# A change to a kernel

A Trainium2 kernel in raw Bass. Each change is traced through the code before it is run; then its result is given, and at the end why.

## The inputs

From the reference program:

~~~python
kernel_name = 'mk_adj_ffn_d2_adj_r2_3fa361'
~~~

The reference program's inputs, by name, type and shape:

~~~text
x: float32 [4096, 128]
adj: int32 [4096, 4096]
L0_gnn_inlayer2: float32 [4096, 128]
L0_gnn_W: float32 [128, 128]
L0_gnn_b: float32 [128]
L0_gnn_w1: float32 [128]
L0_gnn_b1: float32 [1]
L0_gnn_w2: float32 [128]
L0_gnn_b2: float32 [1]
L0_ffn_sW1: float32 [128, 128]
L0_ffn_sb1: float32 [128]
L0_ffn_sW2: float32 [128, 128]
L0_ffn_sb2: float32 [128]
L0_ffn_sW3: float32 [128, 128]
L0_ffn_sb3: float32 [128]
L0_ffn_eW1: float32 [4, 128, 128]
L0_ffn_eb1: float32 [4, 128]
L0_ffn_eW2: float32 [4, 128, 64]
L0_ffn_eb2: float32 [4, 64]
L0_ffn_eW3: float32 [4, 64, 128]
L0_ffn_eb3: float32 [4, 128]
L0_ffn_gW: float32 [128, 4]
L0_ffn_gb: float32 [4]
L1_gnn_Wq: float32 [128, 128]
L1_gnn_Wk: float32 [128, 128]
L1_gnn_Wv: float32 [128, 128]
L1_gnn_weightr: float32 [128, 128]
L1_gnn_weightd: float32 [128, 128]
L1_gnn_bias: float32 [128]
L1_ffn_hl_w: float32 [4, 32, 128]
L1_ffn_hl_b: float32 [4, 32]
L1_ffn_wq: float32 [4, 4, 32, 32]
L1_ffn_wk: float32 [4, 32, 32]
L1_ffn_wv: float32 [4, 32, 32]
L1_ffn_gate_w: float32 [4, 4, 128]
L1_ffn_gate_b: float32 [4, 4]
L1_ffn_ln_g: float32 [32]
L1_ffn_ln_b: float32 [32]
L1_ffn_fc1_w: float32 [32, 32]
L1_ffn_fc1_b: float32 [32]
L1_ffn_fc2_w: float32 [32, 32]
L1_ffn_fc2_b: float32 [32]
L1_ffn_fnorm_g: float32 [32]
L1_ffn_fnorm_b: float32 [32]
L1_ffn_fgate_w: float32 [4, 128]
~~~

## The kernel

This version passes the check below. Parts that the changes do not touch are left out, as marked.

~~~python
from contextlib import ExitStack
import concourse.bass as bass
from concourse import mybir
ALU = mybir.AluOpType
ACT = mybir.ActivationFunctionType
AX = mybir.AxisListType
F32 = mybir.dt.float32
BF16 = mybir.dt.bfloat16
F16 = mybir.dt.float16
I32 = mybir.dt.int32
P = 128
N = 4096
D = 128
NT = N // P
CT = 4
CW = CT * P
NC = N // CW
# ... lines 18 to 25 left out
class Count:
    def __init__(self, sem, per=0, credit=0):
        self.sem, self.per, self.credit = sem, per, credit
    def after(self, turn, k):
        return turn * self.per + (self.credit + k)
class Chain:
    def __init__(self, eng, sem, turn=0, per=0):
        self.eng, self.sem, self.base, self.k, self.per = eng, sem, turn * per, 0, per
    def link(self, ins):
        self.k += 1
        ins.then_inc(self.sem, 1)
        self.eng.wait_ge(self.sem, self.base + self.k)
class Core:
    def __init__(self, nc, ctx):
        self.nc, self.ctx = nc, ctx
        self.X = self.sb(ctx, "X", [P, NT, D], F32)
        self.ident = self.sb(ctx, "ident", [P, P], F32)
        self.identb = self.sb(ctx, "identb", [P, P], BF16)
        self.negbig = self.sb(ctx, "negbig", [P, P], BF16)
        self.ones = self.sb(ctx, "ones", [P, P], F32)
    def sb(self, ctx, name, shape, dt):
        return ctx.enter_context(self.nc.sbuf_tensor(name, shape, dt))
    def ps(self, ctx, name, shape, dt=F32):
        return ctx.enter_context(self.nc.psum_tensor(name, shape, dt))
    def sem(self, name):
        return self.ctx.enter_context(self.nc.semaphore(name))
# ... lines 52 to 56 left out
        def _(sp):
            sp.dma_start(k.X[:], x.rearrange("(t p) f -> p t f", p=P)).then_inc(x_in, 16)
            sp.wait_ge(x_in, 16)
        @block.gpsimd
        def _(pool):
            pool.memset(k.ones[:], 1.0).then_inc(made, 1)
            for m in (k.ident, k.identb, k.negbig):
                pool.memset(m[:], 0.0).then_inc(zeroed, 1)
            pool.wait_ge(zeroed, 3)
            for m, fill in ((k.ident, 1.0), (k.identb, 1.0), (k.negbig, -BIG)):
                pool.affine_select(out=m[:], in_=m[:], compare_op=ALU.not_equal, fill=fill, base=0,
                                   pattern=[[-1, P]], channel_multiplier=1).then_inc(made, 1)
def stage_layernorm(k, tag, Y, YT=None):
# ... lines 70 to 74 left out
        pt = k.ps(ctx, f"{tag}_pt", [P, 2, CW])
        stats, steps, var_in, std_out = (k.sem(f"{tag}_stats"), k.sem(f"{tag}_steps"), k.sem(f"{tag}_var"),
                                         k.sem(f"{tag}_std"))
# ... lines 78 to 103 left out
            def _(act):
                act.wait_ge(var_in, 1)
                nc.scalar.activation(std, var, ACT.Sqrt).then_inc(std_out, 1)
                if YT is not None:
                    for c in range(NC):
                        act.wait_ge(turned, c + 1)
                        nc.scalar.activation(YT[:, c * CW:(c + 1) * CW], pt[:, c % 2], ACT.Copy).then_inc(moved, 1)
            if YT is not None:
                @block.tensor
                def _(pe):
                    for c in range(NC):
                        pe.wait_ge(y_done, (c + 1) * CT)
                        if c >= 2:
                            pe.wait_ge(moved, c - 1)
                        for t in range(CT):
                            mm = nc.tensor.matmul(pt[:, c % 2, t * P:(t + 1) * P], Y[:, c * CT + t, :],
                                                  k.ident[:], start=(t == 0), stop=True, skip_group_check=True)
                        mm.then_inc(turned, 1)
def stage_gat_vectors(k, g, a):
    nc = k.nc
    with ExitStack() as ctx:
# ... lines 125 to 127 left out
        cols = k.sb(ctx, "gat_cols", [P, 5], F32)
# ... lines 129 to 134 left out
        loaded, steps, prod = k.sem("gatv_loaded"), k.sem("gatv_steps"), k.sem("gatv_A_done")
        f_done, rows, moved, summed = k.sem("gatv_f"), k.sem("gatv_rows"), k.sem("gatv_moved"), k.sem("gatv_sum")
        sv_done, filled = k.sem("gatv_sv"), k.sem("gatv_filled")
        with nc.Block() as block:
            @block.sync
            def _(sp):
                sp.dma_start(W[:], a["W"]).then_inc(loaded, 16)
                for i, v in enumerate((a["w1"], a["w2"], a["b"])):
                    sp.dma_start(cols[:, i:i + 1], v.rearrange("(p o) -> p o", o=1)).then_inc(loaded, 16)
                for i, v in enumerate((a["b1"], a["b2"])):
                    sp.dma_start(cols[:, 3 + i:4 + i], v.rearrange("(o p) -> o p", o=1).broadcast_to([P, 1])).then_inc(loaded, 16)
                sp.dma_start(in2[:], a["inlayer2"].rearrange("(t p) f -> p t f", p=P)).then_inc(loaded, 16)
            @block.gpsimd
            def _(pool):
                pool.memset(g.row0[:], 0.0).then_inc(filled, 1)
                pool.wait_ge(filled, 1)
                pool.memset(g.row0[0:1, :], 1.0).then_inc(filled, 1)
                pool.memset(g.V[:, :, D:D + 1], 1.0).then_inc(filled, 1)
# ... lines 153 to 178 left out
            def _(act):
                for i, dst in enumerate((g.f1row, g.f2row)):
                    for c in range(NC):
                        n = i * NC + c
                        act.wait_ge(rows, n + 1)
                        nc.scalar.activation(dst[:, c * CW:(c + 1) * CW], pF[:, n % 2], ACT.Copy).then_inc(moved, 1)
            @block.vector
            def _(dve):
# ... lines 187 to 191 left out
                for i in range(2):
# ... lines 193 to 195 left out
                    dve.tensor_scalar(g.fcol[:, i], g.fcol[:, i], kap[:, i:i + 1], None, ALU.add).then_inc(f_done, 1)
# ... lines 197 to 199 left out
                dve.wait_ge(summed, 1)
                dve.tensor_copy(g.sumV[:], pS[:]).then_inc(sv_done, 1)
def stage_gat(k, g, adj):
    nc = k.nc
    QW = N // 4
    QN = 4 * CT
    AS = 4
    TS = 2
# ... lines 208 to 234 stand in the diff
        summed = Count(k.sem("gat_added"), NT, TS)
        probs = Count(k.sem("gat_probs_done"), NT, LS)
# ... lines 237 to 242 stand in the diff
                with sp.Fori(0, NC) as c:
                    for q in range(QN):
                        t, w, s = q // 4, q % 4, q % AS
                        sp.wait_ge(converted.sem, converted.after(c, q + 1 - AS))
                        sp.dma_start(A[:, s], adj[bass.ds((c * CT + t) * P, P), w * QW:(w + 1) * QW]).then_inc(adj_in[s], 16)
            @block.vector
            def _(dve):
                dve.sem_inc(converted.sem, AS)
# ... lines 251 to 268 stand in the diff
                    ch.link(dve.tensor_scalar(F, F, FLOOR, None, ALU.max))
                    ch.link(dve.tensor_tensor(z, F, g.fcol[:, 0, bass.ds(c * CT, CT)], ALU.add))
                    ch.link(dve.tensor_scalar(M, z, SLOPE, None, ALU.mult))
# ... lines 272 to 315 stand in the diff
                        if j + 1 < NT:
                            logit(j + 1)
                        act.wait_ge(summed.sem, summed.after(c, j + 1))
# ... lines 319 to 373 stand in the diff
        self.fcol = k.sb(ctx, "gat_fcol", [P, 2, NT], F32)
        self.f1row = k.sb(ctx, "gat_f1row", [P, N], F32)
        self.f2row = k.sb(ctx, "gat_f2row", [P, N], BF16)
# ... lines 377 to 403 stand in the diff
            def _(sp):
                sp.dma_start(out.rearrange("(t p) f -> p t f", p=P), k.X[:]).then_inc(stored, 16)
                sp.wait_ge(stored, 16)
def emit_softmax4(dve, chain, lg, tmp, exp_in, exp_out, turn=0):
    def wide(a):
        return a.unsqueeze(2).broadcast_to([P, NT, 4])
# ... lines 410 to 415 left out
def stage_moe(k, a, Y, YT):
    nc = k.nc
    U = 1 + N_EXP
    with ExitStack() as ctx:
# ... lines 420 to 439 left out
        loaded, steps, gated = k.sem("moe_loaded"), k.sem("moe_steps"), k.sem("moe_gated")
# ... lines 441 to 475 left out
            def _(pool):
                pool.memset(H2[:], 1.0).then_inc(ones_ok, 1)
# ... lines 478 to 583 left out
def stage_graph_attention(k, a):
    nc = k.nc
    H, DH = G_HEADS, G_DH
    QW = N // 4
    QN = 4 * CT
    AS = 2
    PSL = 4
    LAG = 3
    U = H * NT
    KB = DH + 32
    with ExitStack() as outer:
# ... lines 595 to 598 left out
        V = k.sb(outer, "ga_V", [P, NT, H, 2 * DH + 1], F16)
        sumV = k.sb(outer, "ga_sumV", [1, H, DH + 1], F32)
        We = k.sb(outer, "ga_We", [DH + 1, 2, H, D + 1], F32)
        We2 = k.sb(outer, "ga_We2", [P, 2, H, D + 1], F32)
        bias = k.sb(outer, "ga_bias", [P, D], F32)
# ... lines 604 to 636 left out
                def _(pool):
                    for n, (tile, value) in enumerate((
                            (one16[:], 1.0), (V[:, :, :, 2 * DH:2 * DH + 1], 1.0), (qB[DH:KB], 0.0), (kB[DH:KB], 0.0),
                            (kB[DH:DH + 2], 1.0), (We2[:, :, :, D:D + 1], 0.0), (We[0:DH, :, :, D:D + 1], 0.0),
                            (We[DH:DH + 1, :, :, 0:D], 0.0), (We[DH:DH + 1, :, :, D:D + 1], 1.0))):
                        pool.memset(tile, value).then_inc(filled, 1)
                        pool.wait_ge(filled, n + 1)
# ... lines 644 to 697 left out
        with ExitStack() as ctx:
# ... lines 699 to 725 left out
            AHEAD = RING - 3
# ... lines 727 to 765 left out
            with nc.Block() as block:
                @block.sync
                def _(sp):
                    with sp.Fori(0, NC) as c:
                        for q in range(QN):
                            t, w, s = q // 4, q % 4, q % AS
                            sp.wait_ge(converted.sem, converted.after(c, q + 1 - AS))
                            sp.dma_start(A[:, s], a["adj"][bass.ds((c * CT + t) * P, P), w * QW:(w + 1) * QW]).then_inc(adj_in[s], 16)
                @block.gpsimd
                def _(pool):
                    pool.memset(ident16[:], 0.0).then_inc(made, 1)
                    pool.wait_ge(made, 1)
                    pool.affine_select(out=ident16[:], in_=ident16[:], compare_op=ALU.not_equal, fill=1.0, base=0,
                                       pattern=[[-1, P]], channel_multiplier=1).then_inc(made, 1)
# ... lines 780 to 784 left out
                    def convert(c, q, par):
                        t, w, s = q // 4, q % 4, q % AS
                        dve.wait_ge(adj_in[s], 16 * (c * (QN // AS) + (q // AS + 1)))
                        dve.tensor_scalar(NM[:, par, t, w * QW:(w + 1) * QW], A[:, s], 0.0, None,
                                          ALU.is_le).then_inc(converted.sem, 1)
# ... lines 790 to 872 left out
                def _(pe):
# ... lines 874 to 911 left out
                    def scores(c, u, par):
# ... lines 913 to 919 left out
                        dst = pt[:, u % 2].unsqueeze(1)
# ... lines 921 to 928 left out
                    def values(c, u):
# ... lines 930 to 934 left out
                        nc.tensor.matmul(poA[:], V[:, j, h, 0:2 * DH], Ph[:, u % PSL], start=(j == 0), stop=(j == NT - 1),
                                         skip_group_check=True)
                        nc.tensor.matmul(poB[:], V[:, j, h, DH:2 * DH + 1], Pl[:, u % PSL], start=(j == 0), stop=False,
                                         skip_group_check=True)
                        nc.tensor.matmul(poB[DH:DH + 1], V[:, j, h, 2 * DH:2 * DH + 1], Ph[:, u % PSL], start=False,
                                         stop=False, skip_group_check=True).then_inc(used.sem, 1)
                    def chunk(c, ring, par):
                        for what, i in chunk_plan(ring):
# ... lines 943 to 948 left out
                            elif what == "lone":
                                if i == 0:
                                    pe.wait_ge(reduced.sem, reduced.after(c, 1))
                                nc.tensor.matmul(poB[:], sumV[:, i], lone[:], start=False, stop=True,
                                                 skip_group_check=True).then_inc(out_done.sem, 1)
# ... lines 954 to 961 left out
def stage_self_attention(k, a, ctx_out):
    nc = k.nc
    H, E, DH = F_HEADS, F_EXP, F_DH
    MR = 3 * DH
    KR = MR + 1
    SCALE = float(DH) ** 0.5
    VW = DH + 1
    AW = DH + N_EXP
    G = H * E
    QW = 2 * CW
    NW = N // QW
    PSL = 4
    LAG = 2
    SX, MIX = ctx_out
    parts = nc.dram_tensor("sa_parts", (2, H * DH, N), F16).ap()
    seen = nc.dram_tensor("sa_seen", (H * DH, N), BF16).ap()
    with ExitStack() as outer:
        V = k.sb(outer, "sa_V", [P, NT, H, VW], F32)
        causA = k.sb(outer, "sa_causA", [P, P], BF16)
# ... lines 981 to 986 stand in the diff
            HL = k.sb(ctx, "sa_HL", [P, P], F32)
            hb = k.sb(ctx, "sa_hb", [P, 1], F32)
            Wv = k.sb(ctx, "sa_Wv", [P, P], F32)
            W = k.sb(ctx, "sa_W", [MR, H, 1 + E, MR], F32)
            YT = k.sb(ctx, "sa_YT", [P, N], F32)
            with ExitStack() as inner:
                Y = k.sb(inner, "sa_Y", [P, NT, D], F32)
# ... lines 994 to 1001 left out
            loaded, filled, late = k.sem("sap_loaded"), k.sem("sap_filled"), k.sem("sap_late")
            proj, biased, split = k.sem("sap_proj"), k.sem("sap_biased"), k.sem("sap_split")
            his, wsplit, stored, seen_at = k.sem("sap_his"), k.sem("sap_wsplit"), k.sem("sap_stored"), k.sem("sap_seen")
            turned, xmoved, vals, vmoved = k.sem("sap_turned"), k.sem("sap_xmoved"), k.sem("sap_vals"), k.sem("sap_vmoved")
            with nc.Block() as block:
                @block.sync
                def _(sp):
# ... lines 1009 to 1013 left out
                    sp.dma_start(gb[:], a["gate_b"].rearrange("h e -> (h e)").rearrange("(o n) -> o n", o=1)
                                 .broadcast_to([P, H * E]).rearrange("p (h e) -> p h e", h=H)).then_inc(late, 16)
# ... lines 1016 to 1024 left out
                def _(pool):
                    for m in (causA, causT, ident16):
                        pool.memset(m[:], 0.0).then_inc(filled, 1)
                    pool.memset(V[:, :, :, DH:VW], 1.0).then_inc(filled, 1)
                    pool.wait_ge(filled, 4)
                    pool.affine_select(out=causA[:], in_=causA[:], compare_op=ALU.is_ge, fill=-BIG, base=0,
                                       pattern=[[-1, P]], channel_multiplier=1).then_inc(filled, 1)
                    pool.affine_select(out=causT[:], in_=causT[:], compare_op=ALU.is_ge, fill=-BIG, base=-P,
# ... lines 1033 to 1038 stand in the diff
                    for c in range(NC):
                        if c >= 2:
                            pe.wait_ge(biased, c - 1)
                        nc.tensor.matmul(pp[:, c % 2], HL[:], YT[:, c * CW:(c + 1) * CW], start=True, stop=True).then_inc(proj, 1)
                    for c in range(NC):
                        pe.wait_ge(biased, c + 1)
# ... lines 1045 to 1052 left out
                def _(act):
                    act.wait_ge(loaded, 48)
                    for c in range(NC):
                        act.wait_ge(proj, c + 1)
                        nc.scalar.activation(sxT[:, c * CW:(c + 1) * CW], pp[:, c % 2], ACT.Identity, bias=hb[:]).then_inc(biased, 1)
                    for c in range(NC):
                        act.wait_ge(biased, c + 1)
                        nc.scalar.activation(hiT[:, c * CW:(c + 1) * CW], sxT[:, c * CW:(c + 1) * CW], ACT.Copy).then_inc(his, 1)
                @block.vector
                def _(dve):
# ... lines 1063 to 1067 left out
                    for c in range(NC):
                        dve.wait_ge(turned, c + 1)
                        dve.tensor_copy(SX[:, c * CT:(c + 1) * CT], px[:, c % 2]).then_inc(xmoved, 1)
                        dve.wait_ge(vals, c + 1)
                        dve.tensor_copy(V[:, c * CT:(c + 1) * CT, :, 0:DH],
                                        pv[:, c % 2].rearrange("p t (h d) -> p t h d", h=H)).then_inc(vmoved, 1)
                        cols = slice(c * CW, (c + 1) * CW)
                        dve.wait_ge(his, c + 1)
                        dve.tensor_tensor(loT[:, cols], sxT[:, cols], hiT[:, cols], ALU.subtract).then_inc(split, 1)
                        dve.tensor_scalar(npT[:, cols], sxT[:, cols], 0.0, None, ALU.not_equal).then_inc(seen_at, 1)
# ... lines 1078 to 1085 stand in the diff
            Pr = k.sb(ctx, "sa_probs", [P, PSL, CW], F32)
# ... lines 1087 to 1093 stand in the diff
            pm = k.ps(ctx, "sa_pm", [P, 2, QW])
            pt = k.ps(ctx, "sa_pt", [P, 2, CW])
            po = k.ps(ctx, "sa_po", [P, CW])
# ... lines 1097 to 1103 left out
            def ring_plan():
                plan = mixed_in(2, 0, pieces(3))
# ... lines 1106 to 1117 left out
            RING = len(ring)
            AHEAD = RING - ahead_from
# ... lines 1120 to 1129 left out
            scored = Count(k.sem("sa_scored"), RING, AHEAD)
            reduced = Count(k.sem("sa_reduced"), RING, 2 + AHEAD)
# ... lines 1132 to 1136 left out
            probs = Count(k.sem("sa_probs_done"), T0[NC], 2)
            used = Count(k.sem("sa_used"), T0[NC], PSL)
            summed_out = Count(k.sem("sa_summed_out"), NC, 1)
            values_in = Count(k.sem("sa_values_in"), 1)
            mixed = Count(k.sem("sa_mixed"), 2 * E, 2 * E)
# ... lines 1142 to 1148 stand in the diff
                    for j in range(TU[c]):
                        u = T0[c] + j
                        plan += [(u, "scores", c, j), (u + LAG + 0.2, "values", c, j)]
                    end = T0[c + 1] - 1 + LAG
                    plan += [(end + 0.25, "sums_out", c), (end + 1.3, "by_token", c), (end + 2.2, "results", c)]
                    if c == NC - 1:
                        plan[-2:] = [(end + 0.9, "by_token", c), (end + 0.95, "results", c)]
                step = (T0[NC] + 1.0) / RING
# ... lines 1157 to 1168 left out
            plan = turn_plan()
            ahead_plan = [("ring", i) for i in range(ahead_from, RING)]
            def piece(c, r):
                per = c // 2 + 1
                t, w = r // per, r % per
                end = (c * CT + t + 1) * P
                return t, w, w * QW, min(end, (w + 1) * QW)
# ... lines 1176 to 1179 left out
            with nc.Block() as block:
                @block.sync
                def _(sp):
                    def load(head, par):
                        rows_ = bass.ds(head * DH, DH)
                        for i, part in enumerate((0, 0, 1)):
# ... lines 1186 to 1192 stand in the diff
                            g = 2 * m + par
                            sp.wait_ge(scored.sem, scored.after(g, PROJ - AHEAD))
                            sp.wait_ge(zout.sem, zout.after(g, 0))
                            load(((g + 1) % G) // E, 1 - par)
# ... lines 1197 to 1206 stand in the diff
                        for e in range(E):
                            w = lg[:, :, e:e + 1].broadcast_to([P, NT, DH])
                            pool.tensor_tensor(tmp[:, min(e, 1)], ATT[:, e, :, 0:DH], w, ALU.mult).then_inc(mixed.sem, 1)
                            pool.wait_ge(mixed.sem, mixed.after(n, e + 1))
                            if 0 < e < E - 1:
                                ch.link(pool.tensor_tensor(tmp[:, 0], tmp[:, 0], tmp[:, 1], ALU.add))
                        out = MIX[:, :, bass.ds(n * DH, DH)]
                        pool.tensor_tensor(out, tmp[:, 0], tmp[:, 1], ALU.add).then_inc(mixed.sem, E)
                        pool.wait_ge(mixed.sem, mixed.after(n, 2 * E))
                @block.tensor
                def _(pe):
                    pe.sem_inc(used.sem, PSL)
                    pe.sem_inc(zin.sem, 1)
# ... lines 1220 to 1227 left out
                    def maxima(i, par):
# ... lines 1229 to 1232 left out
                        for o in range(a0, a1, CW):
                            o1 = min(a1, o + CW)
                            diag = last and o1 == a1
                            mm = nc.tensor.matmul(pm[:, i % 2, o - a0:o1 - a0], q, KS[0:MR, par, o:o1], start=True, stop=not diag,
                                                  skip_group_check=True)
# ... lines 1238 to 1241 left out
                    def row(g, i):
                        n = row_count(i)
                        pe.wait_ge(mcol.sem, mcol.after(g, 3 * (n - 1)))
                        for t in range(CT):
                            mm = nc.tensor.matmul(pm[0:1, i % 2, t * P:(t + 1) * P], mh[:, n % 2, t:t + 1], ident16[:],
                                                  start=(t == 0), stop=True, skip_group_check=True)
                        mm.then_inc(scored.sem, 1)
# ... lines 1249 to 1258 left out
                    def values(g, c, j):
# ... lines 1260 to 1267 left out
                        mm.then_inc(used.sem, 1)
                    def scores(g, c, j, par):
                        u = T0[c] + j
                        o = first_query(c, j)
                        pe.wait_ge(probs.sem, probs.after(g, u + 1 - 2))
                        if j == 0:
                            done = [i for i in rows if ring[i][1] == c][0]
                            pe.wait_ge(reduced.sem, reduced.after(g, done + 1 - (RING if done >= ahead_from else 0)))
# ... lines 1276 to 1279 left out
                        if diag:
                            d = (j - c * CT) * P
                            mm = nc.tensor.matmul(pt[:, u % 2, o:d + P], k.identb[:], causT[:, P - (d - o):2 * P],
                                                  start=False, stop=True, skip_group_check=True)
                        mm.then_inc(trans.sem, 1)
                    def by_token(g, c):
                        pe.wait_ge(summed_out.sem, summed_out.after(g, c + 1))
                        pe.wait_ge(zout.sem, zout.after(g, c))
                        for t in range(CT):
# ... lines 1289 to 1295 stand in the diff
                        pe.get_value_cache().nocache = True
                        with pe.Fori(0, E // 2) as m:
                            pe.get_value_cache().nocache = True
                            for par in range(2):
                                g = pe.snap(n * E + m * 2 + par)
                                g_next = pe.snap((n * E + m * 2 + par + 1) % G)
# ... lines 1302 to 1313 left out
                def _(act):
                    act.sem_inc(probs.sem, 2)
                    def high(g, i, par):
                        s, w = ring[i][1:]
                        act.wait_ge(scored.sem, scored.after(g, i + 1))
                        dst = (QS if s else KS)[0:MR, 1 - par, w * QW:(w + 1) * QW]
# ... lines 1320 to 1342 left out
                def _(dve):
# ... lines 1344 to 1347 left out
                    def low(g, i, par):
                        s, w = ring[i][1:]
                        cols = slice(w * QW, (w + 1) * QW)
# ... lines 1351 to 1359 left out
                    def use_ring(g, i, par):
                        what, c, r = ring[i]
# ... lines 1362 to 1426 left out
def stage_feed_forward(k, a, SX, MIX):
# ... lines 1428 to 1432 left out
    with ExitStack() as ctx:
# ... lines 1434 to 1446 left out
        pt = k.ps(ctx, "ff_pt", [P, 2, CW])
# ... lines 1448 to 1450 left out
        loaded, steps, std_in, std_out = k.sem("ff_loaded"), k.sem("ff_steps"), k.sem("ff_std_in"), k.sem("ff_std_out")
        centred, squared, scaled, gained = k.sem("ff_centred"), k.sem("ff_squared"), k.sem("ff_scaled"), k.sem("ff_gained")
        normed, turned, tmoved = k.sem("ff_normed"), k.sem("ff_turned"), k.sem("ff_tmoved")
        hid, relued, masked, outp, omoved = (k.sem("ff_hid"), k.sem("ff_relued"), k.sem("ff_masked"), k.sem("ff_out"),
                                             k.sem("ff_omoved"))
        logits, e_in, e_out, added = k.sem("ff_logits"), k.sem("ff_exp_in"), k.sem("ff_exp_out"), k.sem("ff_added")
# ... lines 1457 to 1461 left out
        with nc.Block() as block:
            @block.sync
            def _(sp):
                for i, name in enumerate(("ln_g", "ln_b", "fnorm_g", "fnorm_b")):
                    sp.dma_start(ln[:, i], a[name].rearrange("(o n) -> o n", o=1).broadcast_to([P, F_DH])).then_inc(loaded, 16)
                sp.dma_start(b2[:], a["fc2_b"].rearrange("(o n) -> o n", o=1).broadcast_to([P, F_DH])).then_inc(loaded, 16)
                sp.dma_start(W1[:], a["fc1B"]).then_inc(loaded, 16)
                sp.dma_start(W2[:], a["fc2B"]).then_inc(loaded, 16)
                sp.dma_start(b1[:], a["fc1b"]).then_inc(loaded, 16)
                sp.dma_start(fg[:], a["fgate_wT"]).then_inc(loaded, 16)
            @block.gpsimd
            def _(pool):
                pool.wait_ge(loaded, 16 * 9)
                for n, X_ in enumerate((FN, FN)):
                    for q in range(QP):
                        pool.wait_ge(scaled, n * QP + q + 1)
                        pool.tensor_tensor(part(X_, q), part(X_, q), ln[:, 2 * n:2 * n + 1].broadcast_to([P, QG, F_DH]),
                                           ALU.mult).then_inc(gained, 1)
# ... lines 1480 to 1544 left out
            def _(dve):
# ... lines 1546 to 1572 left out
                for c in range(NC + 1):
                    if c < NC:
                        cols = slice(c * CW, (c + 1) * CW)
                        dve.wait_ge(relued, c + 1)
                        dve.scalar_tensor_tensor(out=H1[:, cols], in0=FT[:, cols], scalar=0.0, in1=H1[:, cols],
                                                 op0=ALU.not_equal, op1=ALU.mult).then_inc(masked, 1)
                    if c >= 1:
# ... lines 1580 to 1582 left out
                        dve.tensor_tensor(v(B[:, i * CT:(i + 1) * CT]), v(pz[:, i % 2]),
                                          b2[:].unsqueeze(1).unsqueeze(1).broadcast_to([P, CT, F_HEADS, F_DH]),
                                          ALU.add).then_inc(omoved, 1)
# ... lines 1586 to 1589 left out
                dve.wait_ge(logits, 1)
                ch.link(dve.tensor_copy(lg[:], pg[:]))
                emit_softmax4(dve, ch, lg[:], sm[:], e_in, e_out)
                gate = lg[:].rearrange("p t h -> p (t h)")
                for q in range(QP):
# ... lines 1595 to 1600 stand in the diff
    r = {"x": get["x"], "adj": get["adj"]}
    for n in ("inlayer2", "W", "b", "w1", "b1", "w2", "b2"):
        r[n] = get["L0_gnn_" + n]
# ... lines 1604 to 1652 left out
~~~

## The check

Each version is built for the chip and then run in the instruction-level simulator with its race detector on. The run must end, and the outputs must be finite and agree with the reference within bounds. A version can fail by a data race, a semaphore race, a deadlock, NaN or inf, wrong values, a read of memory that it has not written, or a refusal by the build. The simulator fills memory that was never written with NaN and refuses most reads of bytes that still belong to an earlier tile.

## Change 1, to the kernel above

~~~diff
--- before.py
+++ after.py
@@ -208,27 +208,29 @@
     LS = 4
     PSL = 4
     LAG = 2
+    RING = QN + 2
     with ExitStack() as ctx:
         A = k.sb(ctx, "gat_adj", [P, AS, QW], I32)
         NM = k.sb(ctx, "gat_nm", [P, 2, CT, N], BF16)
         L = k.sb(ctx, "gat_logits", [P, LS, CW], F32)
         Pr = k.sb(ctx, "gat_probs", [P, PSL, CW], F32)
-        f1c = k.sb(ctx, "gat_f1c", [P, CW], F32)
+        f1c = k.sb(ctx, "gat_f1c", [P, 2, CW], F32)
         mx = k.sb(ctx, "gat_mx", [P, CT, 4], F32)
         m4 = k.sb(ctx, "gat_m4", [P, 4, CT], F32)
         ecol = k.sb(ctx, "gat_ecol", [P, CT], F32)
-        erow = k.sb(ctx, "gat_erow", [1, CW], F32)
-        Mrow = k.sb(ctx, "gat_Mrow", [P, CW], BF16)
+        erow = k.sb(ctx, "gat_erow", [1, 2, CW], F32)
+        Mrow = k.sb(ctx, "gat_Mrow", [P, 2, CW], BF16)
         rd = k.sb(ctx, "gat_rd", [P, CT], F32)
         pm = k.ps(ctx, "gat_pm", [P, 2, QW])
         pt = k.ps(ctx, "gat_pt", [P, TS, CW])
         po = k.ps(ctx, "gat_po", [P, CT, 2 * P])
         adj_in = [k.sem(f"gat_adj_in{s}") for s in range(AS)]
         converted = Count(k.sem("gat_converted"), QN, AS)
-        biased = Count(k.sem("gat_biased"), QN + 2)
-        reduced = Count(k.sem("gat_reduced"), QN + 2, 2)
+        biased = Count(k.sem("gat_biased"), RING)
+        reduced = Count(k.sem("gat_reduced"), RING, 2)
         mcol = Count(k.sem("gat_mcol"), 1)
         steps = k.sem("gat_steps")
+        rsteps = k.sem("gat_rsteps")
         f1_here = Count(k.sem("gat_f1_here"), 1)
         masked = Count(k.sem("gat_masked"), NT)
         logits = Count(k.sem("gat_logits_done"), NT)
@@ -237,6 +239,17 @@
         used = Count(k.sem("gat_probs_used"), NT, PSL)
         out_done = Count(k.sem("gat_out"), 1)
         out_moved = Count(k.sem("gat_out_moved"), CT, CT)
+        def chunk_plan(prepare):
+            plan = []
+            for j in range(NT):
+                plan += [(j, "mask", j), (j + LAG + 0.2, "values", j)]
+            plan += [(NT - 1 + LAG + 0.3, "finish", 0)]
+            if prepare:
+                step = (NT - 2.0) / RING
+                for q in range(QN):
+                    plan += [((q + 0.1) * step, "convert", q), ((q + 1.0) * step, "piece", q)]
+                plan += [(NT - 1.5, "row", 0), (NT - 0.5, "row", 1)]
+            return [p[1:] for p in sorted(plan, key=lambda p: p[0])]
         with nc.Block() as block:
             @block.sync
             def _(sp):
@@ -251,18 +264,17 @@
                 dve.sem_inc(reduced.sem, 2)
                 dve.sem_inc(summed.sem, TS)
                 dve.sem_inc(out_moved.sem, CT)
-                def convert(c, q):
+                def convert(c, q, par):
                     t, w, s = q // 4, q % 4, q % AS
-                    dve.wait_ge(adj_in[s], 16 * (c * (QN // AS) + q // AS + 1))
-                    dve.tensor_scalar(NM[:, bass.ds(c % 2, 1), t, w * QW:(w + 1) * QW], A[:, s:s + 1], 0.0, None,
-                                      ALU.is_le).then_inc(converted.sem, 1)
-                def chunk(c, convert_next):
-                    ch = Chain(dve, steps, c, 9)
-                    for q in range(QN):
-                        dve.wait_ge(biased.sem, biased.after(c, q + 1))
-                        dve.tensor_reduce(mx[:, q // 4, q % 4:q % 4 + 1], pm[:, q % 2], AX.X, ALU.max).then_inc(reduced.sem, 1)
+                    dve.wait_ge(adj_in[s], 16 * (c * (QN // AS) + (q // AS + 1)))
+                    dve.tensor_scalar(NM[:, par, t, w * QW:(w + 1) * QW], A[:, s], 0.0, None, ALU.is_le).then_inc(converted.sem, 1)
+                def piece(c, q):
+                    dve.wait_ge(biased.sem, biased.after(c, q + 1))
+                    dve.tensor_reduce(mx[:, q // 4, q % 4:q % 4 + 1], pm[:, q % 2], AX.X, ALU.max).then_inc(reduced.sem, 1)
+                    if q < QN - 1:
+                        return
+                    ch = Chain(dve, steps, c, 6)
                     dve.wait_ge(reduced.sem, reduced.after(c, QN))
-                    dve.tensor_copy(f1c[:].unsqueeze(1), g.f1row[:, bass.ds(c * CW, CW)].unsqueeze(1)).then_inc(f1_here.sem, 1)
                     F, z, M, Mn = (m4[:, i] for i in range(4))
                     ch.link(dve.tensor_reduce(F, mx[:], AX.X, ALU.max))
                     ch.link(dve.tensor_scalar(ecol[:], F, -BIG / 2, None, ALU.is_lt))
@@ -272,44 +284,58 @@
                     ch.link(dve.tensor_tensor(M, M, z, ALU.max))
                     dve.scalar_tensor_tensor(out=Mn, in0=g.fcol[:, 0, bass.ds(c * CT, CT)], scalar=SLOPE, in1=M,
                                              op0=ALU.mult, op1=ALU.subtract).then_inc(mcol.sem, 1)
-                    dve.wait_ge(biased.sem, biased.after(c, QN + 1))
-                    dve.tensor_copy(Mrow[:], pm[:, 0, 0:CW]).then_inc(reduced.sem, 1)
-                    dve.wait_ge(biased.sem, biased.after(c, QN + 2))
-                    ch.link(dve.tensor_copy(erow[:], pm[0:1, 1, 0:CW]))
-                    ch.link(dve.tensor_copy(k.lone[:, bass.ds(c * CT, CT)], ecol[:]))
-                    dve.sem_inc(reduced.sem, 1)
-                    for j in range(NT):
-                        s = j % TS
-                        dve.wait_ge(masked.sem, masked.after(c, j + 1))
-                        dve.wait_ge(logits.sem, logits.after(c, j + 1))
-                        dve.tensor_tensor(L[:, j % LS], pt[:, s], L[:, j % LS], ALU.add).then_inc(summed.sem, 1)
-                        if convert_next and j % 2 == 1:
-                            convert(c + 1, j // 2)
-                    dve.wait_ge(out_done.sem, out_done.after(c, 1))
-                    dve.reciprocal(rd[:], po[:, :, D]).then_inc(steps, 1)
-                    return ch
-                def finish(c):
-                    dve.wait_ge(steps, (c + 1) * 9)
-                    for t in range(CT):
-                        xt = k.X[:, bass.ds(c * CT + t, 1), :]
-                        dve.scalar_tensor_tensor(out=xt, in0=po[:, t:t + 1, 0:D], scalar=rd[:, t:t + 1], in1=xt,
-                                                 op0=ALU.mult, op1=ALU.add).then_inc(out_moved.sem, 1)
+                def row(c, i, par):
+                    s = (QN + i) % 2
+                    dve.wait_ge(biased.sem, biased.after(c, QN + i + 1))
+                    if i == 0:
+                        dve.tensor_copy(Mrow[:, par], pm[:, s, 0:CW]).then_inc(reduced.sem, 1)
+                        return
+                    dve.tensor_copy(erow[:, par], pm[0:1, s, 0:CW]).then_inc(reduced.sem, 1)
+                    dve.tensor_scalar(k.lone[:, bass.ds(c * CT, CT)], ecol[:], 1.0, None, ALU.mult).then_inc(rsteps, 1)
+                    dve.tensor_scalar(f1c[:, par:par + 1], g.f1row[:, bass.ds(c * CW, CW)].unsqueeze(1), 1.0, None,
+                                      ALU.mult).then_inc(f1_here.sem, 1)
+                    dve.wait_ge(rsteps, 2 * c + 1)
+                def chunk(c, par, prepare):
+                    for what, i in chunk_plan(prepare):
+                        if what == "mask":
+                            s = i % TS
+                            dve.wait_ge(masked.sem, masked.after(c, i + 1))
+                            dve.wait_ge(logits.sem, logits.after(c, i + 1))
+                            dve.tensor_tensor(L[:, i % LS], pt[:, s], L[:, i % LS], ALU.add).then_inc(summed.sem, 1)
+                        elif what == "convert":
+                            convert(c + 1, i, 1 - par)
+                        elif what == "piece":
+                            piece(c + 1, i)
+                        elif what == "row":
+                            row(c + 1, i, 1 - par)
+                        elif what == "finish":
+                            dve.wait_ge(out_done.sem, out_done.after(c, 1))
+                            dve.reciprocal(rd[:], po[:, :, D]).then_inc(rsteps, 1)
+                            dve.wait_ge(rsteps, 2 * c + (3 if prepare else 2))
+                            for t in range(CT):
+                                xt = k.X[:, bass.ds(c * CT + t, 1), :]
+                                dve.scalar_tensor_tensor(out=xt, in0=po[:, t:t + 1, 0:D], scalar=rd[:, t:t + 1], in1=xt,
+                                                         op0=ALU.mult, op1=ALU.add).then_inc(out_moved.sem, 1)
                 for q in range(QN):
-                    convert(0, q)
-                with dve.Fori(0, NC - 1) as c:
-                    chunk(c, True)
-                    finish(c)
-                chunk(NC - 1, False)
-                finish(NC - 1)
+                    convert(0, q, 0)
+                    piece(0, q)
+                for i in range(2):
+                    row(0, i, 0)
+                with dve.Fori(0, NC // 2 - 1) as m:
+                    dve.get_value_cache().nocache = True
+                    for par in range(2):
+                        chunk(dve.snap(2 * m + par), par, True)
+                chunk(NC - 2, 0, True)
+                chunk(NC - 1, 1, False)
             @block.scalar
             def _(act):
                 act.sem_inc(probs.sem, LS)
-                with act.Fori(0, NC) as c:
+                def chunk(c, par):
                     def logit(j):
                         act.wait_ge(probs.sem, probs.after(c, j + 1 - LS))
                         if j == 0:
                             act.wait_ge(f1_here.sem, f1_here.after(c, 1))
-                        nc.scalar.activation(L[:, j % LS], f1c[:], ACT.Relu, bias=g.f2s[:, 1, j:j + 1],
+                        nc.scalar.activation(L[:, j % LS], f1c[:, par], ACT.Relu, bias=g.f2s[:, 1, j:j + 1],
                                              scale=1 - SLOPE).then_inc(logits.sem, 1)
                     logit(0)
                     for j in range(NT):
@@ -319,55 +345,78 @@
                         act.wait_ge(used.sem, used.after(c, j + 1 - PSL))
                         nc.scalar.activation(Pr[:, j % PSL], L[:, j % LS], ACT.Exp,
                                              bias=g.f2s[:, 0, j:j + 1]).then_inc(probs.sem, 1)
+                with act.Fori(0, NC // 2) as m:
+                    act.get_value_cache().nocache = True
+                    for par in range(2):
+                        chunk(act.snap(2 * m + par), par)
             @block.tensor
             def _(pe):
                 pe.sem_inc(used.sem, PSL)
-                with pe.Fori(0, NC) as c:
-                    par = c % 2
-                    for q in range(QN):
-                        t, w = q // 4, q % 4
-                        pe.wait_ge(converted.sem, converted.after(c, q + 1))
-                        pe.wait_ge(reduced.sem, reduced.after(c, q + 1 - 2))
-                        for h in range(2):
-                            o = w * QW + h * CW
-                            dst = pm[:, q % 2, h * CW:(h + 1) * CW]
-                            nc.tensor.matmul(dst, k.negbig[:], NM[:, bass.ds(par, 1), t, o:o + CW], start=True, stop=False)
-                            mm = nc.tensor.matmul(dst, g.row0[:], g.f2row[:, o:o + CW], start=False, stop=True)
-                        mm.then_inc(biased.sem, 1)
+                def piece(c, q, par):
+                    t, w = q // 4, q % 4
+                    pe.wait_ge(converted.sem, converted.after(c, q + 1))
+                    pe.wait_ge(reduced.sem, reduced.after(c, q + 1 - 2))
+                    for h in range(2):
+                        o = w * QW + h * CW
+                        dst = pm[:, q % 2, h * CW:(h + 1) * CW]
+                        nc.tensor.matmul(dst, k.negbig[:], NM[:, par, t, o:o + CW], start=True, stop=False)
+                        mm = nc.tensor.matmul(dst, g.row0[:], g.f2row[:, o:o + CW], start=False, stop=True)
+                    mm.then_inc(biased.sem, 1)
+                def row(c, i):
+                    s = (QN + i) % 2
                     pe.wait_ge(mcol.sem, mcol.after(c, 1))
-                    pe.wait_ge(reduced.sem, reduced.after(c, QN))
+                    pe.wait_ge(reduced.sem, reduced.after(c, QN + i + 1 - 2))
                     for t in range(CT):
-                        mm = nc.tensor.matmul(pm[:, 0, t * P:(t + 1) * P], m4[:, 3, t:t + 1].broadcast_to([P, P]),
-                                              k.ident[:], start=(t == 0), stop=True, skip_group_check=True)
+                        cols = slice(t * P, (t + 1) * P)
+                        if i == 0:
+                            mm = nc.tensor.matmul(pm[:, s, cols], m4[:, 3, t:t + 1].broadcast_to([P, P]), k.ident[:],
+                                                  start=(t == 0), stop=True, skip_group_check=True)
+                        else:
+                            mm = nc.tensor.matmul(pm[0:1, s, cols], ecol[:, t:t + 1], k.ident[:], start=(t == 0), stop=True,
+                                                  skip_group_check=True)
                     mm.then_inc(biased.sem, 1)
+                def mask(c, j, par):
+                    pe.wait_ge(summed.sem, summed.after(c, j + 1 - TS))
+                    if j == 0:
+                        pe.wait_ge(reduced.sem, reduced.after(c, RING))
+                    nc.tensor.matmul(pt[:, j % TS], g.row0[:], Mrow[:, par], start=True, stop=False, skip_group_check=True)
                     for t in range(CT):
-                        mm = nc.tensor.matmul(pm[0:1, 1, t * P:(t + 1) * P], ecol[:, t:t + 1],
-                                              k.ident[:], start=(t == 0), stop=True, skip_group_check=True)
-                    mm.then_inc(biased.sem, 1)
-                    pe.wait_ge(reduced.sem, reduced.after(c, QN + 2))
-                    for j in range(NT + LAG):
-                        if j < NT:
-                            pe.wait_ge(summed.sem, summed.after(c, j + 1 - TS))
-                            nc.tensor.matmul(pt[:, j % TS], g.row0[:], Mrow[:], start=True, stop=False, skip_group_check=True)
+                        mm = nc.tensor.matmul(pt[:, j % TS, t * P:(t + 1) * P], NM[:, par, t, j * P:(j + 1) * P], k.negbig[:],
+                                              start=False, stop=(t == CT - 1), skip_group_check=True)
+                    mm.then_inc(masked.sem, 1)
+                def values(c, i):
+                    pe.wait_ge(probs.sem, probs.after(c, i + 1))
+                    if i == 0:
+                        pe.wait_ge(out_moved.sem, out_moved.after(c, 0))
+                    for t in range(CT):
+                        mm = nc.tensor.matmul(po[:, t, 0:D + 1], Pr[:, i % PSL, t * P:(t + 1) * P], g.V[:, i, :],
+                                              start=(i == 0 and t % 2 == 0), stop=False, skip_group_check=True)
+                    mm.then_inc(used.sem, 1)
+                def chunk(c, par, prepare):
+                    for what, i in chunk_plan(prepare):
+                        if what == "mask":
+                            mask(c, i, par)
+                        elif what == "values":
+                            values(c, i)
+                        elif what == "piece":
+                            piece(c + 1, i, 1 - par)
+                        elif what == "row":
+                            row(c + 1, i)
+                        elif what == "finish":
                             for t in range(CT):
-                                mm = nc.tensor.matmul(pt[:, j % TS, t * P:(t + 1) * P],
-                                                      NM[:, bass.ds(par, 1), t, j * P:(j + 1) * P], k.negbig[:],
-                                                      start=False, stop=(t == CT - 1), skip_group_check=True)
-                            mm.then_inc(masked.sem, 1)
-                        i = j - LAG
-                        if i < 0:
-                            continue
-                        pe.wait_ge(probs.sem, probs.after(c, i + 1))
-                        if i == 0:
-                            pe.wait_ge(out_moved.sem, out_moved.after(c, 0))
-                        for t in range(CT):
-                            mm = nc.tensor.matmul(po[:, t, 0:D + 1], Pr[:, i % PSL, t * P:(t + 1) * P], g.V[:, i, :],
-                                                  start=(i == 0 and t % 2 == 0), stop=False, skip_group_check=True)
-                        mm.then_inc(used.sem, 1)
-                    for t in range(CT):
-                        mm = nc.tensor.matmul(po[:, t, 0:D + 1], erow[0:1, t * P:(t + 1) * P], g.sumV[0:1, :],
-                                              start=False, stop=True, skip_group_check=True)
-                    mm.then_inc(out_done.sem, 1)
+                                mm = nc.tensor.matmul(po[:, t, 0:D + 1], erow[0:1, par, t * P:(t + 1) * P], g.sumV[0:1, :],
+                                                      start=False, stop=True, skip_group_check=True)
+                            mm.then_inc(out_done.sem, 1)
+                for q in range(QN):
+                    piece(0, q, 0)
+                for i in range(2):
+                    row(0, i)
+                with pe.Fori(0, NC // 2 - 1) as m:
+                    pe.get_value_cache().nocache = True
+                    for par in range(2):
+                        chunk(pe.snap(2 * m + par), par, True)
+                chunk(NC - 2, 0, True)
+                chunk(NC - 1, 1, False)
 class Gat:
     def __init__(self, k, ctx):
         self.V = k.sb(ctx, "gat_V", [P, NT, D + 1], F32)
@@ -377,27 +426,25 @@
         self.row0 = k.sb(ctx, "gat_row0", [P, P], BF16)
         self.sumV = k.sb(ctx, "gat_sumV", [P, D + 1], F32)
         self.f2s = k.sb(ctx, "gat_f2s", [P, 2, NT], F32)
-def build(nc, a, out):
+def build(nc, a, out, upto=99, since=1):
     with ExitStack() as top:
         k = Core(nc, top)
         k.lone = k.sb(top, "lone", [P, NT], BF16)
+        if since > 1:
+            with nc.Block() as block:
+                @block.gpsimd
+                def _(pool):
+                    pool.memset(k.lone[:], 0.0)
         stage_constants(k, a["x"])
         with ExitStack() as ctx:
+          if since <= 1:
             g = Gat(k, ctx)
             stage_layernorm(k, "ln0", g.V[:, :, 0:D])
             stage_gat_vectors(k, g, a)
-            stage_gat(k, g, a["adj"])
-        with ExitStack() as ctx:
-            Y = k.sb(ctx, "moe_Y", [P, NT, D], F32)
-            YT = k.sb(ctx, "moe_YT", [P, N], F32)
-            stage_layernorm(k, "ln1", Y[:], YT)
-            stage_moe(k, a, Y, YT)
-        stage_graph_attention(k, a)
-        with ExitStack() as ctx:
-            SX = k.sb(ctx, "sa_SX", [P, NT, D], F32)
-            MIX = k.sb(ctx, "sa_MIX", [P, NT, D], F32)
-            stage_self_attention(k, a, (SX, MIX))
-            stage_feed_forward(k, a, SX, MIX)
+            if upto >= 1:
+                stage_gat(k, g, a["adj"])
+        if upto >= 2:
+            build_rest(k, a, upto, since)
         stored = k.sem("stored")
         with nc.Block() as block:
             @block.sync
@@ -981,6 +1028,9 @@
         causT = k.sb(outer, "sa_causT", [P, 2 * P], BF16)
         ident16 = k.sb(outer, "sa_ident16", [P, P], F16)
         two = k.sb(outer, "sa_two", [KR, G * (AW + 1) + P], F32)
+        KS = k.sb(outer, "sa_KS", [KR, 2, N], F16)
+        NP = k.sb(outer, "sa_NP", [KR, 2, N], BF16)
+        OT = k.sb(outer, "sa_OT", [KR, CW], F32)
         W16 = k.sb(outer, "sa_W16", [MR, H, 1 + E, MR], F16)
         gb = k.sb(outer, "sa_gb", [P, H, E], F32)
         with ExitStack() as ctx:
@@ -1033,6 +1083,9 @@
                                        pattern=[[1, 2 * P]], channel_multiplier=-1).then_inc(filled, 1)
                     pool.affine_select(out=ident16[:], in_=ident16[:], compare_op=ALU.not_equal, fill=1.0, base=0,
                                        pattern=[[-1, P]], channel_multiplier=1).then_inc(filled, 1)
+                    for n, (tile, value) in enumerate(((KS[MR:KR], 1.0), (NP[:], 1.0), (OT[:], 0.0))):
+                        pool.wait_ge(filled, 7 + n)
+                        pool.memset(tile, value).then_inc(filled, 1)
                 @block.tensor
                 def _(pe):
                     pe.wait_ge(loaded, 48)
@@ -1078,8 +1131,6 @@
         with ExitStack() as ctx:
             XS = k.sb(ctx, "sa_XS", [MR, N], F16)
             QS = k.sb(ctx, "sa_QS", [KR, 2, N], F16)
-            KS = k.sb(ctx, "sa_KS", [KR, 2, N], F16)
-            NP = k.sb(ctx, "sa_NP", [KR, 2, N], BF16)
             Vc = k.sb(ctx, "sa_Vc", [P, NT, VW], F32)
             ATT = k.sb(ctx, "sa_ATT", [P, E, NT, AW], F32)
             tmp = k.sb(ctx, "sa_tmp", [P, 2, NT, DH], F32)
@@ -1087,7 +1138,6 @@
             mx = k.sb(ctx, "sa_mx", [P, 2, CT, NW], F32)
             mc = k.sb(ctx, "sa_mc", [P, 2, CT], F32)
             mh = k.sb(ctx, "sa_mh", [P, 2, CT], F16)
-            OT = k.sb(ctx, "sa_OT", [KR, CW], F32)
             rd = k.sb(ctx, "sa_rd", [P, CT], F32)
             lg = k.sb(ctx, "sa_lg", [P, NT, E], F32)
             sm = k.sb(ctx, "sa_sm", [P, NT], F32)
@@ -1142,7 +1192,7 @@
             gates = Count(k.sem("sa_gates"), 1)
             rds = k.sem("sa_rds")
             steps, psteps = k.sem("sa_steps"), k.sem("sa_psteps")
-            e_in, e_out, ready = k.sem("sa_exp_in"), k.sem("sa_exp_out"), k.sem("sa_ready")
+            e_in, e_out = k.sem("sa_exp_in"), k.sem("sa_exp_out")
             def turn_plan():
                 plan = []
                 for c in range(NC):
@@ -1186,7 +1236,6 @@
                             sp.dma_start(XS[i * DH:(i + 1) * DH], parts[part][rows_, :]).then_inc(x_in.sem, 16)
                         for i in range(2):
                             sp.dma_start(NP[i * 64:i * 64 + DH, par], seen[rows_, :]).then_inc(x_in.sem, 16)
-                    sp.wait_ge(ready, 3)
                     load(0, 0)
                     with sp.Fori(0, G // 2) as m:
                         for par in range(2):
@@ -1197,10 +1246,6 @@
                     sp.wait_ge(x_in.sem, (G + 1) * 5 * 16)
                 @block.gpsimd
                 def _(pool):
-                    pool.memset(OT[:], 0.0).then_inc(ready, 1)
-                    pool.memset(NP[:], 1.0).then_inc(ready, 1)
-                    pool.wait_ge(ready, 2)
-                    pool.memset(KS[MR:KR], 1.0).then_inc(ready, 1)
                     with pool.Fori(0, H) as n:
                         ch = Chain(pool, psteps, n, E - 2)
                         pool.wait_ge(gates.sem, gates.after(n, 1))
@@ -1289,7 +1334,6 @@
                             mm = nc.tensor.matmul(pz[:, t], OT[:, t * P:(t + 1) * P], two[:, bass.ds(g * (AW + 1), P)],
                                                   start=(t == 0), stop=True, skip_group_check=True)
                         mm.then_inc(zin.sem, 1)
-                    pe.wait_ge(ready, 3)
                     for _, i in ahead_plan:
                         use_ring(-1, 0, i, 1)
                     with pe.Fori(0, H) as n:
@@ -1595,6 +1639,21 @@
                     ch.link(dve.tensor_tensor(part(FN, q), part(FN, q), wide(gate, q), ALU.mult))
                     x = k.X[:, q * QT:(q + 1) * QT]
                     dve.tensor_tensor(x, x, FN[:, q * QT:(q + 1) * QT], ALU.add).then_inc(added, 1)
+def build_rest(k, a, upto, since):
+    if upto >= 2 >= since:
+        with ExitStack() as ctx:
+            Y = k.sb(ctx, "moe_Y", [P, NT, D], F32)
+            YT = k.sb(ctx, "moe_YT", [P, N], F32)
+            stage_layernorm(k, "ln1", Y[:], YT)
+            stage_moe(k, a, Y, YT)
+    if upto >= 3 >= since:
+        stage_graph_attention(k, a)
+    if upto >= 4:
+        with ExitStack() as ctx:
+            SX = k.sb(ctx, "sa_SX", [P, NT, D], F32)
+            MIX = k.sb(ctx, "sa_MIX", [P, NT, D], F32)
+            stage_self_attention(k, a, (SX, MIX))
+            stage_feed_forward(k, a, SX, MIX)
 def lay_out(inputs):
     import numpy as np
     get = {n: np.ascontiguousarray(np.asarray(v)) for n, v in inputs.items()}
~~~

### Trace

1. Hunks in order.
- `stage_gat` head: `RING = QN + 2 = 18`. `f1c`, `erow` and `Mrow` gain a parity axis, and a new semaphore `rsteps` appears.
- `chunk_plan`: a sorted timetable of mask, values, convert, piece, row and finish.
- DVE: `piece` and `row` are split out, and `convert` takes `par`. `chunk` runs the timetable, and preparation of chunk c+1 is interleaved. `steps` goes from 9 to 6 per chunk.
- ACT: `f1c[:, par]`, with the loop unrolled by two.
- PE: the same split, touching `pm`, `pt`, `po`, `biased`, `masked`, `used` and `out_done`.
- `build`: parameters `upto` and `since`, with the rest moved to `build_rest`.
- Self attention: `KS`, `NP` and `OT` move to `outer`. Their memsets move to the earlier block on `filled`, and `ready` goes away with its three waits.

2. The timetable by number, with NT = 32, LAG = 2, NC = 8, QN = 16. `step = 30/18 = 1.667`. Convert q is at (q+0.1)*1.667 and piece q at (q+1)*1.667, so piece 15 is at 26.67. Row 0 is at 30.5, mask 31 at 31, row 1 at 31.5, values 31 at 33.2 and finish at 33.3. So within one chunk's plan, `row` 1 of chunk c+1 always comes before `finish` of chunk c.

3. `pm` slots on PE. Do pieces overwrite an unread slot? `reduced` starts at 2, and each chunk adds 16 pieces plus 2 rows = 18 = RING. Piece q of chunk 0 waits for 2+q-1, so q-1 reduces are done and slot q%2 has been drained by piece q-2. Piece 0 of chunk 1 waits for 18+2-1 = 19, which is 17 increments: the `Mrow` copy out of slot 0 is done. Piece 1 waits for 20, and the `erow` copy out of slot 1 is done. Row 0 waits for 2+15 = 17, so piece 14 has left slot 0; row 1 waits for 18, so piece 15 has left slot 1. Writers and readers of `pm` are ordered.

4. `Chain(dve, steps, c, 6)`. The links are F reduce, `ecol`, F max, z add, M mult and M max: six, matching `per` = 6. The reciprocal has left `steps`, and so have the `erow` and `lone` links. Chunk 1 starts at base 6, and the final `scalar_tensor_tensor` raises `mcol` once per chunk. This counter agrees. Could rewriting `ecol` in piece 15 of chunk 1 meet PE's read of it in row 1 of chunk 0? DVE's `wait_ge(biased.sem, biased.after(c, QN + i + 1))` in row 1 was met only after those matmuls completed.

5. `rsteps`. Who increments it? Only two lines: the `k.lone` `tensor_scalar` in `row` with i = 1, and `dve.reciprocal(rd[:], po[:, :, D]).then_inc(rsteps, 1)` in `finish`. Both are on DVE. The credits at the top of the vector block name `converted`, `reduced`, `summed` and `out_moved`, not `rsteps`, and the semaphore is created fresh here. Waits are `dve.wait_ge(rsteps, 2 * c + 1)` in `row` and `2 * c + (3 if prepare else 2)` in `finish`.

6. By hand. Prologue `row(0, 1, 0)`: `rsteps` goes 0 to 1, and the wait is 2*0+1 = 1, met. In `chunk(0, 0, True)`, at 31.5, the call is `row(c + 1, i, 1 - par)` = `row(1, 1, 1)`: the `lone` instruction makes `rsteps` 2, `f1_here` goes to 2, and then the wait is 2*1+1 = 3. The next increment would be chunk 0's reciprocal, at 33.3 in the same plan and behind this wait in DVE's own stream.

7. Can something else supply the third count? The count at row c, for c >= 1, is c+1 rows plus c-1 finishes (chunks 0 to c-2) = 2c, while the wait asks for 2c+1. It is short by one for every c from 1 on. The `finish` wait is consistent with that order: at chunk 0 it is 1 + 1 + 1 = 3 = 2*0+3, and at chunk 7 it is 8 rows + 8 finishes = 16 = 2*7+2. So the plan really places the row first, and only the row's constant is wrong. Would the sort put finish earlier? No: 33.3 > 31.5, and with `prepare` both stand in one list. DVE stops for good inside its first loop iteration.

8. What the others do then. PE passes values 31 and finish of chunk 0 and raises `out_done` to 1. In chunk 1, masks 0 and 1 are issued; mask 2 needs `summed` for chunk 1, which DVE never gives. ACT gets two logits further on `f1_here` = 2 and stops at its own wait on `summed`. SP is stuck on `converted` for chunk 2. No engine can move.

9. Could a race come before that point? `f1c` parity 1 is written for chunk 1; ACT reads parity 0 in chunk 0. `Mrow` and `erow` likewise go to the other parity. `NM` parity 1 is written by convert for chunk 1 while PE reads parity 0, and its pieces wait on `converted`. `A` slots wait for `converted` minus AS, and `adj_in` waits give 16*(c*4 + q//4 + 1). `pt` slot j%2 waits for `summed`, with credit 2. Mask 0 waits for `reduced.after(0, RING)` = 20, covering `Mrow`, and the `erow` copy is counted in the same 18. `L` slot j%4 is written by ACT only after `probs` shows Exp j-4 done. `mx` is reused in chunk 1 well after the `steps` waits have closed chunk 0's reduce. Nothing unordered appears.

10. PSUM and operands in `stage_gat`. `pm` is 8 KiB, `pt` 4 KiB and `po` 4 KiB: 16 KiB, all eight banks, unchanged. The growth in SBUF is 2 + 2 + 1 KiB per partition. `row` reads `pm` on DVE with a single PSUM input, and the `tensor_scalar` operands lie in SBUF, which the engine may read.

11. Self attention. `filled` reaches 7 after four memsets and three selects, so `7 + n` is met in turn for n = 0, 1, 2. The moved memsets write the same buffers in an earlier block than their readers. `KS` and `NP` add 32 KiB and `OT` 2 KiB to the prologue's live set. The buffers in the omitted lines prevent an exact total, and the large sizes that print leave room. `build_rest` with defaults 99 and 1 runs every stage in the old order. These are reached only after the graph stage ends.

12. Weighing. The one fault found is certain on every schedule, since it depends only on DVE's own program order: `wait_ge(rsteps, 3)` with the value at 2 and every remaining increment behind it. No earlier race or illegal operand stands in front of it. The forecast is a hang in chunk 0 of `stage_gat`.

Verdict before the run: it deadlocks (chance of passing: 3 in 100).

### Result

The version deadlocked.

~~~text
DeadlockException: Deadlock detected!
simulate(): machine quiescent with 5 timeline(s) still parked — deadlock:
  Core 0: DVE waits for an instruction of its own.
  The program has branches, so an instruction said to be still to come may never run.
  Core 0: DVE is stuck at I-53062 (FusedRegOps, just before kernel.py:313): gat_rsteps (Sem128) is 2 and must be >= 3. DVE I-1607 (TensorScalarPtr, kernel.py:294) adds 1 on each pass of its loop, and DVE is stuck in that loop at I-53062; 6 more instructions would add to it.
  Core 0: SP is stuck at I-52940 (FusedRegOps, just before kernel.py:260): gat_converted (Sem123) is 36 and must be >= 37. DVE I-681 (TensorScalarPtr, kernel.py:270) adds 1 on each pass of its loop, and DVE is stuck in that loop at I-53062; 47 more instructions would add to it.
  Core 0: PL is stuck at I-8313 (EventSemaphore): barrier_Pool_Activation_PE_DVE_SP_gather (Sem96) is 0 and must be >= 4. SP I-8310 (Drain) would add 1, but comes 38 instructions after I-52940, where SP is stuck; 43 more instructions would add to it.
  Core 0: PE is stuck at I-53495 (FusedRegOps, just before kernel.py:362): gat_converted (Sem123) is 36 and must be >= 37. DVE I-681 (TensorScalarPtr, kernel.py:270) adds 1 on each pass of its loop, and DVE is stuck in that loop at I-53062; 47 more instructions would add to it.
  Core 0: ACT is stuck at I-53296 (FusedRegOps, just before kernel.py:346): gat_added (Sem132) is 34 and must be >= 35. DVE I-669 (TensorTensor, kernel.py:304) adds 1 on each pass of its loop, and DVE is stuck in that loop at I-53062; 127 more instructions would add to it.
~~~

## Trying a fix

Steps 6 and 7 found this: DVE's parked `gat_rsteps` wait, 2 against 3, is row 1 of chunk 1 asking for chunk 0's later reciprocal. A repair must supply exact targets: 1 for the prologue row, 2c afterwards; passing them in preserves both waits, unlike a credit.

~~~diff
--- before.py
+++ after.py
@@ -285,5 +285,5 @@
                     dve.scalar_tensor_tensor(out=Mn, in0=g.fcol[:, 0, bass.ds(c * CT, CT)], scalar=SLOPE, in1=M,
                                              op0=ALU.mult, op1=ALU.subtract).then_inc(mcol.sem, 1)
-                def row(c, i, par):
+                def row(c, i, par, closed):
                     s = (QN + i) % 2
                     dve.wait_ge(biased.sem, biased.after(c, QN + i + 1))
@@ -295,5 +295,5 @@
                     dve.tensor_scalar(f1c[:, par:par + 1], g.f1row[:, bass.ds(c * CW, CW)].unsqueeze(1), 1.0, None,
                                       ALU.mult).then_inc(f1_here.sem, 1)
-                    dve.wait_ge(rsteps, 2 * c + 1)
+                    dve.wait_ge(rsteps, closed)
                 def chunk(c, par, prepare):
                     for what, i in chunk_plan(prepare):
@@ -308,5 +308,5 @@
                             piece(c + 1, i)
                         elif what == "row":
-                            row(c + 1, i, 1 - par)
+                            row(c + 1, i, 1 - par, 2 * c + 2)
                         elif what == "finish":
                             dve.wait_ge(out_done.sem, out_done.after(c, 1))
@@ -321,5 +321,5 @@
                     piece(0, q)
                 for i in range(2):
-                    row(0, i, 0)
+                    row(0, i, 0, 1)
                 with dve.Fori(0, NC // 2 - 1) as m:
                     dve.get_value_cache().nocache = True
~~~

The prologue row reaches 1, the rows inside chunks 0 to 6 reach 2c + 2, and their finishes reach 2c + 3; the last finish reaches 16. Every target then equals the increments issued ahead of it on DVE. No storage is added. The main risk is a fault in later chunks or in self attention that the hang hid; the printed counts and parity buffers show none, so a pass is likely. Chance of passing: 88 in 100.

The patched version passed the check.

The run confirms that exact targets let every stage finish; the patched version was not run on a chip. The patch cures the fault: each row waits for its own `k.lone` instruction and for the increments of `rsteps` that stand before it on DVE, and no later count. It gives up none of the interleaving. The "must" in the try is too strong: one semaphore for the rows and another for the reciprocals, each counted from one per chunk, would also ask only for increments that stand ahead of the wait (not run). The self-attention and `build` hunks were not tested alone.

## Why change 1 failed

The code decides this: a wait is unmeetable when the only increments still missing stand behind it in the same engine's program order. Before the change, `Chain` counted the `k.lone` link on `steps` with 9 per chunk, and each chunk's row and reciprocal were issued before the next chunk's row, so the count fitted the order.

A chip would hang too (not run): the order is DVE's own program order, and the Trainium skill's page on hangs lists unsatisfiable semaphore waits as a cause.

The trace in hindsight. The forecast was right. Steps 6 and 7 decided it.

Step 8 is false in taking mask 2's wait on `summed` as PE's stopping point; masks 0 and 1 are issued. In chunk 1's plan piece 0 of chunk 2 sorts at 1.67, ahead of mask 2 at 2, so PE stops at `converted.after(2, 1)` = 32 + 4 + 1 = 37, as the message says. SP's and ACT's places in that step agree with the message.

Step 11's "leave room" rested on left-out lines. The patched version, which differs only in the targets of the row's wait, settles that doubt and the ordering questions of steps 3 and 9 for the simulator.

To carry over. When work for the next chunk is interleaved into the current one, recount every cumulative wait whose increments change order. Where one engine both raises the semaphore and waits on it, count in that engine's issue order, for the prologue and for every chunk.
